# Pre-norm attention plus FP8 feed-forward in hand-synchronised Bass: reworked start-up credits, output-bias add on GpSimd, per-slot output semaphores and extra waits on reused scratch

A Trainium2 kernel in raw Bass, reviewed for correctness before it was run.

## The reference

~~~python
import numpy as np
import jax
import jax.numpy as jnp
def _softmax(x, axis=-1):
    return jax.nn.softmax(x, axis=axis)
def _gelu(x):
    return jax.nn.gelu(x, approximate=True)
def _silu(x):
    return jax.nn.silu(x)
def _sigmoid(x):
    return jax.nn.sigmoid(x)
def _layernorm(x, axis=-1, eps=1e-05):
    m = jnp.mean(x, axis=axis, keepdims=True)
    v = jnp.var(x, axis=axis, keepdims=True)
    return (x - m) / jnp.sqrt(v + eps)
def _scatter_add(tgt, idx, src, axis=0):
    return tgt.at[idx].add(src)
def _segment_sum(src, seg, n):
    return jax.ops.segment_sum(src, seg, n)
kernel_name = 'mk_seq_preln_d1_jaxref_r4_3aadac'
def setup_inputs(seed: int=0):
    np.random.seed(seed)
    _w = jnp.asarray
    def _L0_attn_setup():
        import jax, jax.numpy as jnp
        import numpy as np
        B, S, D = (4, 256, 512)
        H, G = (16, 2)
        HD = D // H
        def rotate_half(x):
            x1, x2 = (x[..., :x.shape[-1] // 2], x[..., x.shape[-1] // 2:])
            return jnp.concatenate([-x2, x1], axis=-1)
        key = jax.random.key(seed)
        ks = jax.random.split(key, 9)
        scale = 0.02
        return {'x': jax.random.normal(ks[0], (B, S, D), jnp.float32), 'wq': jax.random.normal(ks[1], (D, D), jnp.float32) * scale, 'bq': jnp.zeros((D,), jnp.float32), 'wk': jax.random.normal(ks[2], (D, G * HD), jnp.float32) * scale, 'bk': jnp.zeros((G * HD,), jnp.float32), 'wv': jax.random.normal(ks[3], (D, G * HD), jnp.float32) * scale, 'bv': jnp.zeros((G * HD,), jnp.float32), 'wo': jax.random.normal(ks[4], (D, D), jnp.float32) * scale, 'bo': jnp.zeros((D,), jnp.float32)}
    _L0_attn_in = _L0_attn_setup()
    def _L0_ffn_setup():
        import jax, jax.numpy as jnp
        import numpy as np
        E4M3_MAX = 448.0
        def _quant_e4m3(t):
            amax = jnp.max(jnp.abs(t)).astype(jnp.float32)
            scale = jnp.maximum(amax / E4M3_MAX, 1e-12)
            fp8 = (t.astype(jnp.float32) / scale).astype(jnp.float8_e4m3fn)
            return (fp8, scale)
        def _scaled_mm(a_fp8, b_fp8, sa, sb):
            acc = jnp.matmul(a_fp8.astype(jnp.float32), b_fp8.astype(jnp.float32))
            return (acc * (sa * sb)).astype(jnp.bfloat16)
        key = jax.random.key(seed)
        k1, k2 = jax.random.split(key)
        x = jax.random.normal(k1, (4, 512, 512), dtype=jnp.bfloat16)
        weight = (jax.random.normal(k2, (512, 512), dtype=jnp.bfloat16) * 0.02).astype(jnp.bfloat16)
        return {'x': x, 'weight': weight}
    _L0_ffn_in = _L0_ffn_setup()
    _d = {'L0_attn_x': _L0_attn_in['x'], 'L0_attn_wq': _L0_attn_in['wq'], 'L0_attn_bq': _L0_attn_in['bq'], 'L0_attn_wk': _L0_attn_in['wk'], 'L0_attn_bk': _L0_attn_in['bk'], 'L0_attn_wv': _L0_attn_in['wv'], 'L0_attn_bv': _L0_attn_in['bv'], 'L0_attn_wo': _L0_attn_in['wo'], 'L0_attn_bo': _L0_attn_in['bo'], 'L0_ffn_weight': _L0_ffn_in['weight']}
    _x0 = _d['L0_attn_x']
    _d['L0_attn_x'] = jax.random.normal(jax.random.fold_in(jax.random.key(seed), 1), (2, 2048, 512), dtype=_x0.dtype)
    del _x0
    return _d
def reference(L0_attn_x, L0_attn_wq, L0_attn_bq, L0_attn_wk, L0_attn_bk, L0_attn_wv, L0_attn_bv, L0_attn_wo, L0_attn_bo, L0_ffn_weight):
    def _L0_attn_ref(x, wq, bq, wk, bk, wv, bv, wo, bo):
        import jax, jax.numpy as jnp
        import numpy as np
        B, S, D = (4, 256, 512)
        H, G = (16, 2)
        HD = D // H
        def rotate_half(x):
            x1, x2 = (x[..., :x.shape[-1] // 2], x[..., x.shape[-1] // 2:])
            return jnp.concatenate([-x2, x1], axis=-1)
        b, s, d = x.shape
        hd = HD
        q = (x @ wq + bq).reshape(b, s, H, hd)
        k = (x @ wk + bk).reshape(b, s, G, hd)
        v = (x @ wv + bv).reshape(b, s, G, hd)
        inv_freq = 1.0 / 2500 ** (jnp.arange(0, hd, 2, dtype=jnp.float32) / hd)
        t = jnp.arange(s, dtype=jnp.float32)
        freqs = jnp.outer(t, inv_freq)
        freqs = jnp.concatenate([freqs, freqs], -1)
        sin = jnp.sin(freqs)[:, None, :]
        cos = jnp.cos(freqs)[:, None, :]
        q = q * cos + rotate_half(q) * sin
        q = q * hd ** (-0.5)
        k = k * cos + rotate_half(k) * sin
        reps = H // G
        k_exp = jnp.repeat(k, reps, axis=2)
        v_exp = jnp.repeat(v, reps, axis=2)
        scores = jnp.einsum('bqhd,bkhd->bhqk', q, k_exp) * hd ** (-0.5)
        attn = jax.nn.softmax(scores, axis=-1)
        out = jnp.einsum('bhqk,bkhd->bqhd', attn, v_exp).reshape(b, s, d)
        return out @ wo + bo
    def _L0_ffn_ref(x, weight):
        import jax, jax.numpy as jnp
        import numpy as np
        E4M3_MAX = 448.0
        def _quant_e4m3(t):
            amax = jnp.max(jnp.abs(t)).astype(jnp.float32)
            scale = jnp.maximum(amax / E4M3_MAX, 1e-12)
            fp8 = (t.astype(jnp.float32) / scale).astype(jnp.float8_e4m3fn)
            return (fp8, scale)
        def _scaled_mm(a_fp8, b_fp8, sa, sb):
            acc = jnp.matmul(a_fp8.astype(jnp.float32), b_fp8.astype(jnp.float32))
            return (acc * (sa * sb)).astype(jnp.bfloat16)
        w_fp8, w_scale = _quant_e4m3(weight)
        x2d = x.reshape(-1, x.shape[-1])
        x_fp8, x_scale = _quant_e4m3(x2d)
        out2d = _scaled_mm(x_fp8, w_fp8.T, x_scale, w_scale)
        return out2d.reshape(*x.shape[:-1], out2d.shape[-1])
    x = L0_attn_x
    x = x + _L0_attn_ref(_layernorm(x, axis=-1), L0_attn_wq, L0_attn_bq, L0_attn_wk, L0_attn_bk, L0_attn_wv, L0_attn_bv, L0_attn_wo, L0_attn_bo)
    x = x + _L0_ffn_ref(_layernorm(x, axis=-1), L0_ffn_weight)
    return x
_drawn_inputs = setup_inputs
def setup_inputs(seed=0):
    import zlib
    import numpy as np
    out = dict(_drawn_inputs(seed))
    spreads = {'L0_attn_bq': (0.0, 0.8),
     'L0_attn_bk': (0.0, 0.8),
     'L0_attn_bv': (0.0, 0.1),
     'L0_attn_bo': (0.0, 0.1)}
    factors = {'L0_attn_wq': 8.0, 'L0_attn_wk': 8.0, 'L0_attn_wv': 8.0}
    for name, (base, spread) in spreads.items():
        noise = np.random.default_rng([zlib.crc32(name.encode()), seed]).standard_normal(out[name].shape)
        drawn = base * np.exp(spread * noise) if base else spread * noise
        out[name] = jnp.asarray(drawn.astype(out[name].dtype))
    for name, factor in factors.items():
        out[name] = (out[name] * factor).astype(out[name].dtype)
    return out
~~~

## The kernel before

This version failed with a data race:

~~~text
RaceCondition: Single-core race (core 0)
READ(half) without proper synchronization with prior op WRITE(half) which is Pool instruction #13, but this READ is only synchronized with Pool instructions through #12.
Prior Instruction I-113 :  PL Memset out=[dt.float32@half_set:[[32, 1], [1, 1]]] mode=Const constant=3204448256  update:S[xn_turned]+=2
Current Instruction I-122 :  PL TensorTensor out=[dt.float32@mom_set:R[Pool_tmp_135][[256, 128], [1, 16]]] in=[dt.float32@mom_set:R[Pool_tmp_129][[256, 128], [1, 16]], dt.float32@half_set:[[32, 128], [1, 16]]] op=AluOpType.pow  update:S[rstd_ready]++1
~~~

~~~python
from contextlib import ExitStack, contextmanager
import numpy as np
import concourse.bass as bass
from concourse import mybir
F32 = mybir.dt.float32
F32R = mybir.dt.float32r
BF16 = mybir.dt.bfloat16
U32 = mybir.dt.uint32
ALU = mybir.AluOpType
ACT = mybir.ActivationFunctionType
AX = mybir.AxisListType
ds = bass.ds
P = 128
EPS = 1e-5
E4M3_MAX = 448.0
class Steps:
    def __init__(self, eng, sem):
        self.eng, self.sem, self.base, self.k = eng, sem, 0, 0
    def did(self, ins):
        ins.then_inc(self.sem, 1)
        self.k += 1
    def settle(self):
        self.eng.wait_ge(self.sem, self.base + self.k)
    @contextmanager
    def loop(self, count, per):
        base, k = self.base, self.k
        with self.eng.Fori(0, count) as i:
            self.base, self.k = base + k + i * per, 0
            yield i
            assert self.k == per, (self.k, per)
        self.base, self.k = base, k + count * per
def layer(nc, x, wq, bq, wk, bk, wv, bv, wo, bo, w_ffn, rope_cos, rope_sin, out):
    B, S, D = x.shape
    HD = rope_cos.shape[1]
    H, G = wq.shape[1] // HD, wk.shape[1] // HD
    KC = D // P
    NT = S // P
    T_ALL = B * NT
    QB = 512
    NQ = S // QB
    TQ = QB // P
    HG = H // G
    QUAD = P // HD
    NQUAD = HG // QUAD
    NC = S // P
    SUM = 4
    KVW = 2 * G * HD
    QKW = D + G * HD
    NR = QKW // HD
    SHIFT_ROW = 3 * HD
    SCALE = 1.0 / HD
    assert KC == 4 and QUAD == 4 and NQUAD == 2 and D == 512 and G == 2
    x_t = x.rearrange("b (t p) d -> p (b t) d", p=P)
    out_t = out.rearrange("b (t p) d -> (b t) p d", p=P)
    with ExitStack() as ctx:
        def sb(name, shape, dt):
            return ctx.enter_context(nc.sbuf_tensor(name, shape, dt))
        def psum(name, shape, dt):
            return ctx.enter_context(nc.psum_tensor(name, shape, dt))
        def sem(name):
            return ctx.enter_context(nc.semaphore(name))
        xs = sb("xs", [P, T_ALL, D], F32)
        w_in = sb("w_in", [P, KC, D + KVW], F32)
        w_out = sb("w_out", [P, KC, D], F32)
        w_ffn_rows = sb("w_ffn_rows", [P, KC, D], BF16)
        w_ffn_t = sb("w_ffn_t", [P, KC, D], BF16)
        b_in = sb("b_in", [P, D + KVW], F32)
        b_out = sb("b_out", [P, D], F32)
        cos_t = sb("cos_t", [P, NT, HD], F32)
        sin_t = sb("sin_t", [P, NT, HD], F32)
        ident = sb("ident", [P, P], F32)
        ident_bf = sb("ident_bf", [P, P], BF16)
        ones = sb("ones", [P, HD], F32)
        q_rot = sb("q_rot", [P, G * NT * HG * HD], F32)
        k_stack = sb("k_stack", [P, G, S], F32R)
        k_cur = sb("k_cur", [P, S], F32R)
        v_all = sb("v_all", [P, NT, G * HD], F32)
        v_cur = sb("v_cur", [P, NT, HD], F32)
        q_stack = sb("q_stack", [P, HG, QB], F32R)
        work = sb("work", [P, 6144], F32)
        recip = sb("recip", [P, QB], F32)
        neg_max = sb("neg_max", [P, SHIFT_ROW + 16], F32)
        stats = sb("stats", [P, T_ALL, 6], F32)
        mom = sb("mom", [P, 8, T_ALL], F32)
        amax = sb("amax", [P, 2, T_ALL], F32)
        half = sb("half", [P, T_ALL], F32)
        sc = sb("sc", [P, 16], F32)
        warm = sb("warm", [P, 2], F32)
        expo = work[:, 0:4096].rearrange("p (s n) -> p s n", s=4)
        sums = work[:, 4096:6144]
        xn = work[:, 0:1024].rearrange("p (u n) -> p u n", u=2)
        xnt = work[:, 1024:2048].rearrange("p (u k n) -> p u k n", u=2, k=KC)
        qk_raw = work[:, 2048:2048 + QKW]
        rot_a = work[:, 2624:2624 + QKW]
        rot_b = work[:, 3200:3200 + QKW]
        k_split = work[:, 4096:5120].rearrange("p (t g n) -> p t g n", t=4, g=G)
        q_split = work[:, 4096:6144].rearrange("p (u h n) -> p u h n", u=2, h=HG)
        att_tile = work[:, 0:1024].rearrange("p (u k n) -> p u k n", u=2, k=KC)
        y = work[:, 0:512]
        y_pow = work[:, 512:1024]
        y_sum = work[:, 3840:4352]
        y_q = work[:, 1024:1536].bitcast(BF16).rearrange("p (u n) -> p u n", u=2)
        y_t = work[:, 1792:2304].bitcast(BF16).rearrange("p (u k n) -> p u k n", u=2, k=KC)
        ffn_bf = work[:, 2304:2816].bitcast(BF16).rearrange("p (u n) -> p u n", u=2)
        final = work[:, 2816:3840].rearrange("p (u n) -> p u n", u=2)
        S_ps = [psum(f"s_ps{i}", [P, 2 * QB], F32) for i in range(2)]
        acc_ps = psum("acc_ps", [P, QB], F32)
        den_ps = psum("den_ps", [P, QB], F32)
        X_ps = [psum(f"x_ps{i}", [P, QB], F32) for i in range(2)]
        x_landed = sem("x_landed")
        w_landed = sem("w_landed")
        pool_step = sem("pool_step")
        dve_step = sem("dve_step")
        act_step = sem("act_step")
        consts_made = sem("consts_made")
        w_amax = sem("w_amax")
        w_amax_all = sem("w_amax_all")
        w_quantised = sem("w_quantised")
        w_turned = sem("w_turned")
        w_stored = sem("w_stored")
        var_ready = sem("var_ready")
        rstd_ready = sem("rstd_ready")
        norm_ready = sem("norm_ready")
        xn_ready = sem("xn_ready")
        xn_turned = sem("xn_turned")
        xnt_stored = sem("xnt_stored")
        projected = sem("projected")
        proj_read = sem("proj_read")
        tile_rotated = sem("tile_rotated")
        k_turned = sem("k_turned")
        k_stored = sem("k_stored")
        kv_current = sem("kv_current")
        q_parted = sem("q_parted")
        q_turned = sem("q_turned")
        q_stored = sem("q_stored")
        pre_scores = sem("pre_scores")
        pre_maxed = sem("pre_maxed")
        pre_turned = sem("pre_turned")
        neg_ready = sem("neg_ready")
        rows_ready = sem("rows_ready")
        shift_stored = sem("shift_stored")
        scores_ready = sem("scores_ready")
        exp_done = sem("exp_done")
        pv_done = sem("pv_done")
        adds_done = sem("adds_done")
        sums_used = sem("sums_used")
        acc_ready = sem("acc_ready")
        att_stored = sem("att_stored")
        att_copied = sem("att_copied")
        att_projected = sem("att_projected")
        res_added = sem("res_added")
        y_amax = sem("y_amax")
        y_amax_all = sem("y_amax_all")
        y_ready = sem("y_ready")
        y_turned = sem("y_turned")
        yt_stored = sem("yt_stored")
        ffn_done = sem("ffn_done")
        ffn_scaled = sem("ffn_scaled")
        final_ready = sem("final_ready")
        stats_done = sem("stats_done")
        stats2_done = sem("stats2_done")
        out_stored = sem("out_stored")
        block = ctx.enter_context(nc.Block())
        def exp_no(n, c, s):
            return n * (2 * NC) + (2 * c + s + 1)
        ADDS = 2 * (SUM - 1)
        def adds_no(n, c, s):
            return n * (NC // SUM * ADDS) + (c // SUM * ADDS + 2 * (c % SUM - 1) + s + 1)
        @block.sync
        def _(sp):
            def load_x(b):
                for c in range(4):
                    t = b * NT + c * (NT // 4)
                    sp.dma_start(xs[:, t:t + NT // 4, :], x_t[:, t:t + NT // 4, :]).then_inc(x_landed, 16)
            load_x(0)
            sp.dma_start(w_in[:, :, 0:D], wq.rearrange("(c p) n -> p c n", p=P)).then_inc(w_landed, 16)
            sp.dma_start(w_in[:, :, D:D + G * HD], wk.rearrange("(c p) n -> p c n", p=P)).then_inc(w_landed, 16)
            sp.dma_start(w_in[:, :, D + G * HD:D + KVW], wv.rearrange("(c p) n -> p c n", p=P)).then_inc(w_landed, 16)
            sp.dma_start(b_in[:, 0:D], bq.partition_broadcast(P)).then_inc(w_landed, 16)
            sp.dma_start(b_in[:, D:D + G * HD], bk.partition_broadcast(P)).then_inc(w_landed, 16)
            sp.dma_start(b_in[:, D + G * HD:D + KVW], bv.partition_broadcast(P)).then_inc(w_landed, 16)
            sp.dma_start(b_out[:], bo.partition_broadcast(P)).then_inc(w_landed, 16)
            sp.dma_start(cos_t[:], rope_cos.rearrange("(t p) n -> p t n", p=P)).then_inc(w_landed, 16)
            sp.dma_start(sin_t[:], rope_sin.rearrange("(t p) n -> p t n", p=P)).then_inc(w_landed, 16)
            sp.dma_start(w_ffn_rows[:], w_ffn.rearrange("(c p) n -> p c n", p=P)).then_inc(w_landed, 16)
            sp.dma_start(w_out[:], wo.rearrange("(c p) n -> p c n", p=P)).then_inc(w_landed, 16)
            sp.wait_ge(x_landed, 64)
            load_x(1)
            with sp.Fori(0, T_ALL // 2) as tp:
                for u in range(2):
                    sp.wait_ge(final_ready, tp * 2 + u + 3)
                    sp.dma_start(out_t[ds(tp * 2 + u, 1)].rearrange("a p d -> (a p) d"),
                                 final[:, u]).then_inc(out_stored, 16)
            sp.wait_ge(out_stored, 32 + 16 * T_ALL)
        W_ALL = 16 * 11
        @block.gpsimd
        def _(pool):
            step = Steps(pool, pool_step)
            step.did(pool.memset(ident[:], 0.0))
            step.did(pool.memset(half[:], -0.5))
            step.did(pool.memset(work[:, 4096:4096 + P], 1.0))
            step.settle()
            step.did(pool.affine_select(out=ident[:], in_=ident[:], compare_op=ALU.not_equal, fill=1.0,
                                        base=0, pattern=[[-1, P]], channel_multiplier=1))
            step.settle()
            pool.tensor_copy(ident_bf[:], ident[:]).then_inc(consts_made, 1)
            pool.wait_ge(w_amax, 1)
            pool.partition_all_reduce(sc[:, 1:2], sc[:, 0:1], P, bass.bass_isa.ReduceOp.max)\
                .then_inc(w_amax_all, 1)
            pool.memset(half[0:1, 0:1], -0.5).then_inc(xn_turned, 2)
            with pool.Fori(0, B) as b:
                pool.wait_ge(var_ready, b + 1)
                pool.tensor_tensor(mom[:, 2, ds(b * NT, NT)], mom[:, 1, ds(b * NT, NT)], half[:, 0:NT], ALU.pow)\
                    .then_inc(rstd_ready, 1)
                pool.wait_ge(rstd_ready, b + 1)
                pool.tensor_tensor(mom[:, 7, ds(b * NT, NT)], mom[:, 0, ds(b * NT, NT)],
                                   mom[:, 2, ds(b * NT, NT)], ALU.mult).then_inc(norm_ready, 1)
            pool.wait_ge(var_ready, B + 1)
            pool.tensor_tensor(mom[:, 2, :], mom[:, 1, :], half[:], ALU.pow).then_inc(rstd_ready, 1)
            pool.wait_ge(y_amax, 1)
            pool.partition_all_reduce(sc[:, 9:10], sc[:, 8:9], P, bass.bass_isa.ReduceOp.max)\
                .then_inc(y_amax_all, 1)
        @block.vector
        def _(dve):
            step = Steps(dve, dve_step)
            def quantise(dst):
                step.did(dve.tensor_scalar(y_pow.bitcast(U32), y.bitcast(U32), 0x7F800000, None, ALU.bitwise_and))
                step.settle()
                step.did(dve.tensor_scalar(y_pow, y_pow, 2.0 ** -6, 1.5 * 2.0 ** 20, ALU.max, ALU.mult))
                step.settle()
                step.did(dve.tensor_tensor(y_sum, y, y_pow, ALU.add))
                step.settle()
                return dve.tensor_tensor(dst, y_sum, y_pow, ALU.subtract)
            def scales(col):
                step.did(dve.tensor_scalar(sc[:, col + 1:col + 2], sc[:, col:col + 1], 1.0 / E4M3_MAX, 1e-12,
                                           ALU.mult, ALU.max))
                step.settle()
                step.did(dve.reciprocal(sc[:, col + 2:col + 3], sc[:, col + 1:col + 2]))
                step.settle()
            def moments(first, n):
                st = lambda k: stats[:, ds(first, n), k:k + 1].rearrange("p t a -> p (t a)")
                m = lambda k: mom[:, k, ds(first, n)]
                step.did(dve.tensor_tensor(m(0), st(1), st(4), ALU.add))
                step.did(dve.tensor_tensor(m(3), st(1), st(4), ALU.subtract))
                step.did(dve.tensor_tensor(m(4), st(2), st(5), ALU.add))
                step.settle()
                step.did(dve.tensor_scalar(m(0), m(0), -0.5, None, ALU.mult))
                step.did(dve.tensor_tensor(m(5), m(3), m(3), ALU.mult))
                step.did(dve.tensor_scalar(m(4), m(4), 1.0 / D, EPS, ALU.mult, ALU.add))
                step.settle()
                return dve.scalar_tensor_tensor(out=m(1), in0=m(5), scalar=0.25, in1=m(4),
                                                op0=ALU.mult, op1=ALU.add)
            dve.memset(ones[:], 1.0).then_inc(proj_read, 1)
            dve.memset(neg_max[:], 0.0).then_inc(att_stored, 1)
            dve.memset(warm[:, 0:1], 0.0).then_inc(res_added, 2)
            dve.memset(sc[:, 13:14], 0.0).then_inc(y_turned, 2)
            dve.memset(sc[:, 14:15], 0.0).then_inc(ffn_scaled, 2)
            dve.memset(sc[:, 15:16], 0.0).then_inc(final_ready, 2)
            dve.memset(recip[:], 0.0).then_inc(out_stored, 32)
            dve.memset(warm[:, 1:2], 0.0).then_inc(k_turned, 1)
            dve.memset(stats[:, 0, :], 0.0).then_inc(k_stored, 2)
            step.did(dve.memset(k_cur[SHIFT_ROW:P, :].bitcast(F32), 0.0))
            step.settle()
            step.did(dve.memset(k_cur[SHIFT_ROW:SHIFT_ROW + 1, :].bitcast(F32), 1.0))
            dve.wait_ge(w_landed, W_ALL)
            dve.tensor_reduce(sc[:, 0:1], w_ffn_rows[:].rearrange("p c n -> p (c n)"), AX.X, ALU.max,
                              apply_absolute_value=True).then_inc(w_amax, 1)
            dve.wait_ge(w_amax_all, 1)
            scales(1)
            for c in range(KC):
                if c >= 2:
                    dve.wait_ge(w_turned, c - 1)
                step.did(dve.tensor_scalar(y, w_ffn_rows[:, c, :], sc[:, 3:4], None, ALU.mult))
                step.settle()
                quantise(y_q[:, c % 2]).then_inc(w_quantised, 1)
                dve.wait_ge(w_quantised, c + 1)
            BATCH = 6 + 7 * NT + (G * NQ) * (TQ + NQUAD)
            def twice(a, h):
                return a[:, :, None, :].broadcast_to([P, h, 2, HD])
            with step.loop(B, BATCH) as b:
                with dve.Fori(0, NT) as t:
                    dve.wait_ge(x_landed, (b + 1) * 64)
                    dve.bn_stats(stats[:, ds(b * NT + t, 1), :].rearrange("p a k -> p (a k)"),
                                 xs[:, ds(b * NT + t, 1), :].rearrange("p a d -> p (a d)"))\
                        .then_inc(stats_done, 1)
                dve.wait_ge(stats_done, b * NT + NT)
                moments(b * NT, NT).then_inc(var_ready, 1)
                with step.loop(NT // 4, 4 * 7) as t4:
                  for tt in range(4):
                    t = t4 * 4 + tt
                    T = b * NT + t
                    dve.wait_ge(projected, T + 1)
                    step.did(dve.tensor_tensor(qk_raw, S_ps[1][:, 0:QKW], b_in[:, 0:QKW], ALU.add))
                    dve.tensor_tensor(v_all[:, ds(t, 1), :].rearrange("p a n -> p (a n)"),
                                      S_ps[1][:, QKW:D + KVW], b_in[:, QKW:D + KVW], ALU.add)\
                        .then_inc(proj_read, 1)
                    step.settle()
                    heads = lambda a: a.rearrange("p (h n) -> p h n", n=HD)
                    cos_b = cos_t[:, ds(t, 1), :].broadcast_to([P, NR, HD])
                    step.did(dve.tensor_tensor(heads(rot_a), heads(qk_raw), cos_b, ALU.mult))
                    for s in range(2):
                        h0, h1 = s * (HD // 2), (1 - s) * (HD // 2)
                        sin_b = sin_t[:, ds(t, 1), h0:h0 + HD // 2].broadcast_to([P, NR, HD // 2])
                        step.did(dve.tensor_tensor(heads(rot_b)[:, :, h0:h0 + HD // 2],
                                                   heads(qk_raw)[:, :, h1:h1 + HD // 2], sin_b, ALU.mult))
                    step.settle()
                    step.did(dve.tensor_tensor(
                        q_rot[:].rearrange("p (g t n) -> p g t n", g=G, t=NT)[:, :, ds(t, 1), :]
                        .rearrange("p g a n -> p g (a n)"),
                        rot_a[:, 0:D].rearrange("p (g n) -> p g n", g=G),
                        rot_b[:, 0:D].rearrange("p (g n) -> p g n", g=G), ALU.add))
                    step.did(dve.tensor_tensor(qk_raw[:, D:QKW], rot_a[:, D:QKW], rot_b[:, D:QKW], ALU.add))
                    step.settle()
                    ks = k_split[:, tt].rearrange("p g (r s n) -> p g r s n", r=2, s=2)
                    k_new = heads(qk_raw[:, D:QKW])
                    if tt == 0:
                        dve.wait_ge(k_turned, b * (NT // 4) + t4 + 1)
                    step.did(dve.tensor_copy(ks[:, :, :, 0, :].bitcast(F32R), twice(k_new, G)))
                    step.settle()
                    dve.tensor_tensor(ks[:, :, :, 1, :], twice(k_new, G), ks[:, :, :, 0, :], ALU.subtract)\
                        .then_inc(tile_rotated, 1)
                with step.loop(G * NQ, TQ + NQUAD) as f:
                    F = b * (G * NQ) + f
                    dve.wait_ge(att_stored, F * NQUAD + 1)
                    for tt in range(TQ):
                        u = tt % 2
                        qs = q_split[:, u].rearrange("p h (s r n) -> p h s r n", s=2, r=2)
                        q_new = q_rot[:, ds((f * TQ + tt) * (HG * HD), HG * HD)].rearrange("p (h n) -> p h n", h=HG)
                        if tt >= 2:
                            dve.wait_ge(q_turned, F * TQ + tt - 1)
                        step.did(dve.tensor_copy(qs[:, :, 0].bitcast(F32R), twice(q_new, HG)))
                        step.settle()
                        dve.tensor_tensor(qs[:, :, 1], twice(q_new, HG), qs[:, :, 0],
                                          ALU.subtract).then_inc(q_parted, 1)
                    with step.loop(NQUAD, 1) as i:
                        n = F * NQUAD + i
                        for c in range(NC):
                            for s in range(2):
                                dve.wait_ge(pre_scores, exp_no(n, c, s))
                                top = sums[:, s * 1024:s * 1024 + 1024]
                                if c == 0:
                                    if s == 0:
                                        dve.wait_ge(q_turned, F * TQ + TQ)
                                    dve.tensor_copy(top, S_ps[s][:]).then_inc(pre_maxed, 1)
                                else:
                                    dve.wait_ge(pre_maxed, exp_no(n, c - 1, s))
                                    dve.tensor_tensor(top, S_ps[s][:], top, ALU.max).then_inc(pre_maxed, 1)
                        dve.wait_ge(pre_turned, n + 1)
                        for s in range(2):
                            dve.tensor_reduce(neg_max[:, SHIFT_ROW + 8 * s:SHIFT_ROW + 8 * s + 8],
                                              S_ps[s][:].rearrange("p (e n) -> p e n", e=8), AX.X, ALU.max,
                                              negate=True).then_inc(neg_ready, 1)
                        for c in range(NC):
                            if c % SUM == 0:
                                continue
                            for s in range(2):
                                add = sums[:, s * 1024:s * 1024 + 1024]
                                dve.wait_ge(exp_done, exp_no(n, c, s))
                                if c % SUM == 1:
                                    if c // SUM:
                                        dve.wait_ge(sums_used, n * (NC // SUM - 1) + c // SUM)
                                    a = expo[:, (2 * (c - 1) + s) % 4]
                                else:
                                    dve.wait_ge(adds_done, adds_no(n, c - 1, s))
                                    a = add
                                dve.tensor_tensor(add, a, expo[:, (2 * c + s) % 4], ALU.add)\
                                    .then_inc(adds_done, 1)
                        dve.wait_ge(acc_ready, n + 1)
                        step.did(dve.reciprocal(recip[:], den_ps[:]))
                        step.settle()
                        dve.tensor_tensor(q_rot[:, ds((f * NQUAD + i) * QB, QB)], acc_ps[:], recip[:], ALU.mult)\
                            .then_inc(att_stored, 1)
                with dve.Fori(0, NT // 2) as tp:
                    for u in range(2):
                        T = b * NT + tp * 2 + u
                        tile = lambda: xs[:, ds(T, 1), :].rearrange("p a d -> p (a d)")
                        dve.wait_ge(att_projected, T + 3)
                        dve.tensor_tensor(tile(), X_ps[u][:], tile(), ALU.add).then_inc(res_added, 1)
                        dve.wait_ge(res_added, T + 3)
                        dve.bn_stats(stats[:, ds(T, 1), :].rearrange("p a k -> p (a k)"), tile()).then_inc(stats2_done, 1)
                        dve.tensor_reduce(amax[:, 0, ds(T, 1)], tile(), AX.X, ALU.max).then_inc(stats2_done, 1)
                        dve.tensor_reduce(amax[:, 1, ds(T, 1)], tile(), AX.X, ALU.min).then_inc(stats2_done, 1)
            dve.wait_ge(stats2_done, 3 * T_ALL)
            moments(0, T_ALL).then_inc(var_ready, 1)
            dve.wait_ge(var_ready, B + 1)
            for k in range(2):
                step.did(dve.tensor_tensor(amax[:, k, :], amax[:, k, :], mom[:, 0, :], ALU.add))
            dve.wait_ge(rstd_ready, B + 1)
            step.settle()
            for k in range(2):
                step.did(dve.tensor_tensor(amax[:, k, :], amax[:, k, :], mom[:, 2, :], ALU.mult))
            step.settle()
            dve.tensor_reduce(sc[:, 8:9], amax[:].rearrange("p k t -> p (k t)"), AX.X, ALU.max,
                              apply_absolute_value=True).then_inc(y_amax, 1)
            dve.wait_ge(y_amax_all, 1)
            scales(9)
            step.did(dve.tensor_tensor(sc[:, 12:13], sc[:, 10:11], sc[:, 2:3], ALU.mult))
            step.did(dve.tensor_scalar(mom[:, 6, :], mom[:, 2, :], sc[:, 11:12], None, ALU.mult))
            step.settle()
            with step.loop(T_ALL // 2, 2 * 4) as tp:
                for u in range(2):
                    T = tp * 2 + u
                    tile = lambda: xs[:, ds(T, 1), :].rearrange("p a d -> p (a d)")
                    step.did(dve.tensor_scalar(y, tile(), mom[:, 0, ds(T, 1)], mom[:, 6, ds(T, 1)],
                                               ALU.add, ALU.mult))
                    step.settle()
                    dve.wait_ge(y_turned, T + 1)
                    quantise(y_q[:, u]).then_inc(y_ready, 1)
                    dve.wait_ge(y_ready, T + 1)
                    dve.wait_ge(ffn_scaled, T + 3)
                    dve.wait_ge(out_stored, T * 16 + 16)
                    dve.tensor_tensor(final[:, u], tile(), ffn_bf[:, u], ALU.add).then_inc(final_ready, 1)
        @block.scalar
        def _(act):
            step = Steps(act, act_step)
            act.wait_ge(res_added, 2)
            step.did(act.activation(warm[:, 0:1], warm[:, 0:1], ACT.Exp))
            step.settle()
            act.activation(warm[:, 0:1], warm[:, 0:1], ACT.Copy).then_inc(att_projected, 2)
            for c in range(KC):
                act.wait_ge(w_turned, c + 1)
                act.activation(w_ffn_t[:, :, c * P:(c + 1) * P],
                               X_ps[c % 2][:].bitcast(BF16)[:, 0:D].rearrange("p (k n) -> p k n", k=KC),
                               ACT.Copy).then_inc(w_stored, 1)
            with act.Fori(0, B) as b:
                with act.Fori(0, NT // 4) as t4:
                    act.wait_ge(norm_ready, b + 1)
                    act.wait_ge(att_stored, b * (G * NQ * NQUAD) + 1)
                    act.wait_ge(res_added, b * NT + 1)
                    for tt in range(4):
                        u = tt % 2
                        T = b * NT + t4 * 4 + tt
                        act.wait_ge(xn_turned, T + 1)
                        act.activation(xn[:, u], xs[:, ds(T, 1), :].rearrange("p a d -> p (a d)"), ACT.Identity,
                                       bias=mom[:, 7, ds(T, 1)], scale=mom[:, 2, ds(T, 1)]).then_inc(xn_ready, 1)
                        act.wait_ge(xn_turned, b * NT + t4 * 4 + tt + 3)
                        act.activation(xnt[:, u].rearrange("p k n -> p (k n)"), S_ps[0][:, u * D:(u + 1) * D],
                                       ACT.Copy).then_inc(xnt_stored, 1)
                    act.wait_ge(k_turned, b * (NT // 4) + t4 + 2)
                    for u in range(2):
                        act.activation(
                            k_stack[:, :, ds(t4 * QB + u * 2 * P, 2 * P)].rearrange("p g (t n) -> p t g n", t=2),
                            X_ps[u][:].rearrange("p (t g n) -> p t g n", t=2, g=G), ACT.Copy)\
                            .then_inc(k_stored, 1)
                with act.Fori(0, G) as g:
                    act.wait_ge(k_stored, (b + 1) * (NT // 2) + 2)
                    act.wait_ge(proj_read, (b + 1) * NT + 1)
                    act.wait_ge(att_stored, (b * G + g) * (NQ * NQUAD) + 1)
                    act.activation(k_cur[0:SHIFT_ROW, :],
                                   k_stack[0:SHIFT_ROW, ds(g, 1), :].rearrange("p a n -> p (a n)").bitcast(F32),
                                   ACT.Copy).then_inc(kv_current, 1)
                    act.activation(v_cur[:], v_all[:, :, ds(g * HD, HD)], ACT.Copy).then_inc(kv_current, 1)
                    with act.Fori(0, NQ) as qb:
                        F = (b * G + g) * NQ + qb
                        for tt in range(TQ):
                            act.wait_ge(q_turned, F * TQ + tt + 1)
                            act.activation(q_stack[:, :, tt * P:(tt + 1) * P],
                                           S_ps[tt % 2][:].rearrange("p (h n) -> p h n", h=HG), ACT.Copy)\
                                .then_inc(q_stored, 1)
                        with act.Fori(0, NQUAD) as i:
                            n = F * NQUAD + i
                            act.wait_ge(rows_ready, n + 1)
                            for s in range(2):
                                act.activation(
                                    q_stack[SHIFT_ROW:SHIFT_ROW + 1, ds(i * QUAD + 2 * s, 2), :]
                                    .rearrange("p h n -> p (h n)"),
                                    S_ps[s][SHIFT_ROW:SHIFT_ROW + 1, :], ACT.Copy).then_inc(shift_stored, 1)
                            for c in range(NC):
                                for s in range(2):
                                    act.wait_ge(scores_ready, exp_no(n, c, s))
                                    if c >= 2:
                                        act.wait_ge(pv_done, n * NC + c - 1)
                                        m = c - 2 if (c - 2) % SUM else c - 1
                                        act.wait_ge(adds_done, adds_no(n, m, s))
                                    act.activation(expo[:, (2 * c + s) % 4], S_ps[s][:], ACT.Exp, scale=SCALE)\
                                        .then_inc(exp_done, 1)
                act.wait_ge(att_stored, (b + 1) * (G * NQ * NQUAD) + 1)
                with act.Fori(0, NQ) as qb:
                    for tt in range(TQ):
                        T = b * NT + qb * TQ + tt
                        act.wait_ge(att_projected, T + 1)
                        act.activation(
                            att_tile[:, tt % 2].rearrange("p (g i) n -> p g i n", g=G),
                            q_rot[:].rearrange("p (g q i n) -> p g q i n", g=G, q=NQ, i=NQUAD)
                            [:, :, ds(qb, 1), :, tt * P:(tt + 1) * P].rearrange("p g a i n -> p g (a i) n"),
                            ACT.Copy).then_inc(att_copied, 1)
            with act.Fori(0, T_ALL // 2) as tp:
                for u in range(2):
                    T = tp * 2 + u
                    act.wait_ge(y_turned, T + 3)
                    act.activation(y_t[:, u].rearrange("p k n -> p (k n)"), S_ps[u][:].bitcast(BF16)[:, 0:D],
                                   ACT.Copy).then_inc(yt_stored, 1)
                    act.wait_ge(ffn_done, T + 1)
                    act.wait_ge(final_ready, T + 1)
                    act.activation(ffn_bf[:, u], X_ps[u][:], ACT.Copy, scale=sc[:, 12:13]).then_inc(ffn_scaled, 1)
        @block.tensor
        def _(pe):
            pe.wait_ge(consts_made, 1)
            for c in range(KC):
                pe.wait_ge(w_quantised, c + 1)
                if c >= 2:
                    pe.wait_ge(w_stored, c - 1)
                for k in range(KC):
                    mm = pe.transpose(X_ps[c % 2][:].bitcast(BF16)[:, k * P:(k + 1) * P],
                                      y_q[:, c % 2, k * P:(k + 1) * P], ident_bf[:])
                mm.then_inc(w_turned, 1)
            pe.wait_ge(w_landed, W_ALL)
            with pe.Fori(0, B) as b:
                with pe.Fori(0, NT // 4) as t4:
                    for tt in range(4):
                        u = tt % 2
                        T = b * NT + t4 * 4 + tt
                        pe.wait_ge(xn_ready, T + 1)
                        for k in range(KC):
                            mm = pe.transpose(S_ps[0][:, u * D + k * P:u * D + (k + 1) * P],
                                              xn[:, u, k * P:(k + 1) * P], ident[:])
                        mm.then_inc(xn_turned, 1)
                        pe.wait_ge(xnt_stored, T + 1)
                        pe.wait_ge(proj_read, T + 1)
                        for k in range(KC):
                            pe.matmul(S_ps[1][:, 0:D], xnt[:, u, k, :], w_in[:, k, 0:D],
                                      start=(k == 0), stop=(k == KC - 1))
                            mm = pe.matmul(S_ps[1][:, D:D + KVW], xnt[:, u, k, :], w_in[:, k, D:D + KVW],
                                           start=(k == 0), stop=(k == KC - 1))
                        mm.then_inc(projected, 1)
                    pe.wait_ge(tile_rotated, b * NT + t4 * 4 + 4)
                    pe.wait_ge(k_stored, b * (NT // 2) + t4 * 2 + 2)
                    for t in range(4):
                        for g in range(G):
                            e = (t % 2) * G + g
                            mm = pe.transpose(X_ps[t // 2][:, e * P:(e + 1) * P], k_split[:, t, g, :], ident[:])
                    mm.then_inc(k_turned, 1)
                with pe.Fori(0, G) as g, pe.Fori(0, NQ) as qb:
                    F = (b * G + g) * NQ + qb
                    for tt in range(TQ):
                        u = tt % 2
                        pe.wait_ge(q_parted, F * TQ + tt + 1)
                        if tt >= 2:
                            pe.wait_ge(q_stored, F * TQ + tt - 1)
                        for h in range(HG):
                            mm = pe.transpose(S_ps[u][:, h * P:(h + 1) * P], q_split[:, u, h, :], ident[:])
                        mm.then_inc(q_turned, 1)
                    pe.wait_ge(q_stored, F * TQ + TQ)
                    with pe.Fori(0, NQUAD) as i:
                        n = F * NQUAD + i
                        def scores(c, rows, free, ready):
                            for s in range(2):
                                if c:
                                    pe.wait_ge(free, exp_no(n, c - 1, s))
                                for j in range(2):
                                    mm = pe.matmul(S_ps[s][:, j * QB:(j + 1) * QB],
                                                   k_cur[0:rows, c * P:(c + 1) * P],
                                                   q_stack[0:rows, ds(i * QUAD + 2 * s + j, 1), :]
                                                   .rearrange("p a n -> p (a n)"), start=True, stop=True)
                                mm.then_inc(ready, 1)
                        def weigh(c):
                            pe.wait_ge(exp_done, exp_no(n, c, 1))
                            if c == 0:
                                pe.wait_ge(att_stored, n + 1)
                            for j in range(QUAD):
                                mm = pe.matmul(acc_ps[j * HD:(j + 1) * HD, :], v_cur[:, c, :],
                                               expo[:, (2 * c + j // 2) % 4, j % 2 * QB:(j % 2 + 1) * QB],
                                               start=(c == 0), stop=(c == NC - 1), tile_position=(0, j * HD))
                            mm.then_inc(pv_done, 1)
                        def count(e):
                            pe.wait_ge(adds_done, adds_no(n, e * SUM + SUM - 1, 1))
                            for j in range(QUAD):
                                mm = pe.matmul(den_ps[j * HD:(j + 1) * HD, :], ones[:],
                                               sums[:, j * QB:(j + 1) * QB],
                                               start=(e == 0), stop=(e == NC // SUM - 1), tile_position=(0, j * HD))
                            return mm
                        pe.wait_ge(kv_current, (b * G + g) * 2 + 2)
                        for c in range(NC):
                            scores(c, SHIFT_ROW, pre_maxed, pre_scores)
                        pe.wait_ge(pre_maxed, exp_no(n, NC - 1, 1))
                        for e in range(16):
                            mm = pe.transpose(S_ps[e // 8][:, e % 8 * P:(e % 8 + 1) * P],
                                              sums[:, e * P:(e + 1) * P], ident[:])
                        mm.then_inc(pre_turned, 1)
                        pe.wait_ge(neg_ready, n * 2 + 2)
                        for e in range(16):
                            mm = pe.transpose(S_ps[e // 8][0:SHIFT_ROW + 1, e % 8 * P:(e % 8 + 1) * P],
                                              neg_max[:, e:e + SHIFT_ROW + 1], ident[:])
                        mm.then_inc(rows_ready, 1)
                        pe.wait_ge(shift_stored, n * 2 + 2)
                        for c in range(NC):
                            scores(c, P, exp_done, scores_ready)
                            if c:
                                weigh(c - 1)
                            if c >= SUM + 1 and c % SUM == 1:
                                count(c // SUM - 1).then_inc(sums_used, 1)
                        weigh(NC - 1)
                        count(NC // SUM - 1).then_inc(acc_ready, 1)
                with pe.Fori(0, NT // 2) as tp:
                    for u in range(2):
                        T = b * NT + tp * 2 + u
                        pe.wait_ge(att_copied, T + 1)
                        pe.wait_ge(res_added, T + 1)
                        for k in range(KC):
                            mm = pe.matmul(X_ps[u][:], att_tile[:, u, k, :], w_out[:, k, :],
                                           start=(k == 0), stop=(k == KC - 1))
                        mm.then_inc(att_projected, 1)
            with pe.Fori(0, T_ALL // 2) as tp:
                for u in range(2):
                    T = tp * 2 + u
                    pe.wait_ge(y_ready, T + 1)
                    for k in range(KC):
                        mm = pe.transpose(S_ps[u][:].bitcast(BF16)[:, k * P:(k + 1) * P],
                                          y_q[:, u, k * P:(k + 1) * P], ident_bf[:])
                    mm.then_inc(y_turned, 1)
                    pe.wait_ge(yt_stored, T + 1)
                    pe.wait_ge(ffn_scaled, T + 1)
                    for k in range(KC):
                        mm = pe.matmul(X_ps[u][:], y_t[:, u, k, :], w_ffn_t[:, k, :],
                                       start=(k == 0), stop=(k == KC - 1))
                    mm.then_inc(ffn_done, 1)
def kernel(**inputs):
    import concourse.bacc as bacc
    from concourse.bass_utils import run_bass_kernel_spmd
    names = ["L0_attn_x", "L0_attn_wq", "L0_attn_bq", "L0_attn_wk", "L0_attn_bk", "L0_attn_wv",
             "L0_attn_bv", "L0_attn_wo", "L0_attn_bo", "L0_ffn_weight"]
    arrays = {n: np.ascontiguousarray(inputs[n]) for n in names}
    seq, hd = arrays["L0_attn_x"].shape[1], 32
    inv_freq = np.float32(1.0) / (2500.0 ** (np.arange(0, hd, 2) / hd)).astype(np.float32)
    angle = np.outer(np.arange(seq, dtype=np.float32), inv_freq).astype(np.float32).astype(np.float64)
    arrays["rope_cos"] = np.concatenate([np.cos(angle), np.cos(angle)], -1).astype(np.float32)
    arrays["rope_sin"] = np.concatenate([-np.sin(angle), np.sin(angle)], -1).astype(np.float32)
    nc = bacc.Bacc("TRN2", target_bir_lowering=False, num_devices=1)
    args = [nc.dram_tensor(n, a.shape, mybir.dt.from_np(a.dtype), kind="ExternalInput").ap()
            for n, a in arrays.items()]
    shape = arrays["L0_attn_x"].shape
    result = nc.dram_tensor("result", shape, F32, kind="ExternalOutput").ap()
    layer(nc, *args, result)
    r = run_bass_kernel_spmd(nc, [arrays], core_ids=[0])
    return r.results[0]["result"]
~~~

## The change

The version replaces start-up memsets that touched live buffers with memsets into a private `spare` tile, so that credits for the pipeline semaphores disturb nothing. It adds the missing output-projection bias by having GpSimd add `b_out` into each `xs` tile once the normalised copy has been taken. Output stores get one semaphore per staging slot. Further waits order the reuse of `qk_raw` and of the scratch shared by `k_split`, `q_split` and `sums`.

~~~diff
--- before.py
+++ after.py
@@ -84,9 +84,9 @@
         mom = sb("mom", [P, 8, T_ALL], F32)
         amax = sb("amax", [P, 2, T_ALL], F32)
         half = sb("half", [P, T_ALL], F32)
         sc = sb("sc", [P, 16], F32)
-        warm = sb("warm", [P, 2], F32)
+        spare = sb("spare", [P, 16], F32)
         expo = work[:, 0:4096].rearrange("p (s n) -> p s n", s=4)
         sums = work[:, 4096:6144]
         xn = work[:, 0:1024].rearrange("p (u n) -> p u n", u=2)
         xnt = work[:, 1024:2048].rearrange("p (u k n) -> p u k n", u=2, k=KC)
@@ -120,8 +120,9 @@
         w_stored = sem("w_stored")
         var_ready = sem("var_ready")
         rstd_ready = sem("rstd_ready")
         norm_ready = sem("norm_ready")
+        bias_added = sem("bias_added")
         xn_ready = sem("xn_ready")
         xn_turned = sem("xn_turned")
         xnt_stored = sem("xnt_stored")
         projected = sem("projected")
@@ -158,9 +159,10 @@
         ffn_scaled = sem("ffn_scaled")
         final_ready = sem("final_ready")
         stats_done = sem("stats_done")
         stats2_done = sem("stats2_done")
-        out_stored = sem("out_stored")
+        out_stored = [sem(f"out_stored{u}") for u in range(2)]
+        W_ALL = 16 * 11
         block = ctx.enter_context(nc.Block())
         def exp_no(n, c, s):
             return n * (2 * NC) + (2 * c + s + 1)
         ADDS = 2 * (SUM - 1)
@@ -189,11 +191,11 @@
             with sp.Fori(0, T_ALL // 2) as tp:
                 for u in range(2):
                     sp.wait_ge(final_ready, tp * 2 + u + 3)
                     sp.dma_start(out_t[ds(tp * 2 + u, 1)].rearrange("a p d -> (a p) d"),
-                                 final[:, u]).then_inc(out_stored, 16)
-            sp.wait_ge(out_stored, 32 + 16 * T_ALL)
-        W_ALL = 16 * 11
+                                 final[:, u]).then_inc(out_stored[u], 16)
+            for u in range(2):
+                sp.wait_ge(out_stored[u], 16 + 16 * (T_ALL // 2))
         @block.gpsimd
         def _(pool):
             step = Steps(pool, pool_step)
             step.did(pool.memset(ident[:], 0.0))
@@ -203,19 +205,23 @@
             step.did(pool.affine_select(out=ident[:], in_=ident[:], compare_op=ALU.not_equal, fill=1.0,
                                         base=0, pattern=[[-1, P]], channel_multiplier=1))
             step.settle()
             pool.tensor_copy(ident_bf[:], ident[:]).then_inc(consts_made, 1)
+            pool.wait_ge(w_landed, W_ALL)
             pool.wait_ge(w_amax, 1)
             pool.partition_all_reduce(sc[:, 1:2], sc[:, 0:1], P, bass.bass_isa.ReduceOp.max)\
                 .then_inc(w_amax_all, 1)
-            pool.memset(half[0:1, 0:1], -0.5).then_inc(xn_turned, 2)
             with pool.Fori(0, B) as b:
                 pool.wait_ge(var_ready, b + 1)
                 pool.tensor_tensor(mom[:, 2, ds(b * NT, NT)], mom[:, 1, ds(b * NT, NT)], half[:, 0:NT], ALU.pow)\
                     .then_inc(rstd_ready, 1)
                 pool.wait_ge(rstd_ready, b + 1)
                 pool.tensor_tensor(mom[:, 7, ds(b * NT, NT)], mom[:, 0, ds(b * NT, NT)],
                                    mom[:, 2, ds(b * NT, NT)], ALU.mult).then_inc(norm_ready, 1)
+                with pool.Fori(0, NT) as t:
+                    pool.wait_ge(xn_ready, b * NT + t + 1)
+                    tile = xs[:, ds(b * NT + t, 1), :].rearrange("p a d -> p (a d)")
+                    pool.tensor_tensor(tile, tile, b_out[:], ALU.add).then_inc(bias_added, 1)
             pool.wait_ge(var_ready, B + 1)
             pool.tensor_tensor(mom[:, 2, :], mom[:, 1, :], half[:], ALU.pow).then_inc(rstd_ready, 1)
             pool.wait_ge(y_amax, 1)
             pool.partition_all_reduce(sc[:, 9:10], sc[:, 8:9], P, bass.bass_isa.ReduceOp.max)\
@@ -249,17 +255,15 @@
                 step.did(dve.tensor_scalar(m(4), m(4), 1.0 / D, EPS, ALU.mult, ALU.add))
                 step.settle()
                 return dve.scalar_tensor_tensor(out=m(1), in0=m(5), scalar=0.25, in1=m(4),
                                                 op0=ALU.mult, op1=ALU.add)
-            dve.memset(ones[:], 1.0).then_inc(proj_read, 1)
-            dve.memset(neg_max[:], 0.0).then_inc(att_stored, 1)
-            dve.memset(warm[:, 0:1], 0.0).then_inc(res_added, 2)
-            dve.memset(sc[:, 13:14], 0.0).then_inc(y_turned, 2)
-            dve.memset(sc[:, 14:15], 0.0).then_inc(ffn_scaled, 2)
-            dve.memset(sc[:, 15:16], 0.0).then_inc(final_ready, 2)
-            dve.memset(recip[:], 0.0).then_inc(out_stored, 32)
-            dve.memset(warm[:, 1:2], 0.0).then_inc(k_turned, 1)
-            dve.memset(stats[:, 0, :], 0.0).then_inc(k_stored, 2)
+            for k, (signal, n) in enumerate([
+                    (proj_read, 1), (att_stored, 1), (res_added, 2), (xn_turned, 2), (y_turned, 2),
+                    (ffn_scaled, 2), (final_ready, 2), (out_stored[0], 16), (out_stored[1], 16), (k_turned, 1), (k_stored, 2),
+                    (att_projected, 2)]):
+                dve.memset(spare[:, k:k + 1], 0.0).then_inc(signal, n)
+            step.did(dve.memset(ones[:], 1.0))
+            step.did(dve.memset(neg_max[:], 0.0))
             step.did(dve.memset(k_cur[SHIFT_ROW:P, :].bitcast(F32), 0.0))
             step.settle()
             step.did(dve.memset(k_cur[SHIFT_ROW:SHIFT_ROW + 1, :].bitcast(F32), 1.0))
             dve.wait_ge(w_landed, W_ALL)
@@ -318,11 +322,13 @@
                     step.did(dve.tensor_copy(ks[:, :, :, 0, :].bitcast(F32R), twice(k_new, G)))
                     step.settle()
                     dve.tensor_tensor(ks[:, :, :, 1, :], twice(k_new, G), ks[:, :, :, 0, :], ALU.subtract)\
                         .then_inc(tile_rotated, 1)
+                    dve.wait_ge(tile_rotated, T + 1)
                 with step.loop(G * NQ, TQ + NQUAD) as f:
                     F = b * (G * NQ) + f
                     dve.wait_ge(att_stored, F * NQUAD + 1)
+                    dve.wait_ge(k_turned, (b + 1) * (NT // 4) + 1)
                     for tt in range(TQ):
                         u = tt % 2
                         qs = q_split[:, u].rearrange("p h (s r n) -> p h s r n", s=2, r=2)
                         q_new = q_rot[:, ds((f * TQ + tt) * (HG * HD), HG * HD)].rearrange("p (h n) -> p h n", h=HG)
@@ -374,8 +380,9 @@
                     for u in range(2):
                         T = b * NT + tp * 2 + u
                         tile = lambda: xs[:, ds(T, 1), :].rearrange("p a d -> p (a d)")
                         dve.wait_ge(att_projected, T + 3)
+                        dve.wait_ge(bias_added, T + 1)
                         dve.tensor_tensor(tile(), X_ps[u][:], tile(), ALU.add).then_inc(res_added, 1)
                         dve.wait_ge(res_added, T + 3)
                         dve.bn_stats(stats[:, ds(T, 1), :].rearrange("p a k -> p (a k)"), tile()).then_inc(stats2_done, 1)
                         dve.tensor_reduce(amax[:, 0, ds(T, 1)], tile(), AX.X, ALU.max).then_inc(stats2_done, 1)
@@ -407,17 +414,14 @@
                     dve.wait_ge(y_turned, T + 1)
                     quantise(y_q[:, u]).then_inc(y_ready, 1)
                     dve.wait_ge(y_ready, T + 1)
                     dve.wait_ge(ffn_scaled, T + 3)
-                    dve.wait_ge(out_stored, T * 16 + 16)
+                    dve.wait_ge(out_stored[u], tp * 16 + 16)
                     dve.tensor_tensor(final[:, u], tile(), ffn_bf[:, u], ALU.add).then_inc(final_ready, 1)
         @block.scalar
         def _(act):
-            step = Steps(act, act_step)
-            act.wait_ge(res_added, 2)
-            step.did(act.activation(warm[:, 0:1], warm[:, 0:1], ACT.Exp))
-            step.settle()
-            act.activation(warm[:, 0:1], warm[:, 0:1], ACT.Copy).then_inc(att_projected, 2)
+            act.wait_ge(proj_read, 1)
+            act.activation(spare[:, 15:16], spare[:, 0:1], ACT.Exp).then_inc(act_step, 1)
             for c in range(KC):
                 act.wait_ge(w_turned, c + 1)
                 act.activation(w_ffn_t[:, :, c * P:(c + 1) * P],
                                X_ps[c % 2][:].bitcast(BF16)[:, 0:D].rearrange("p (k n) -> p k n", k=KC),
@@ -539,9 +543,8 @@
                             pe.wait_ge(q_stored, F * TQ + tt - 1)
                         for h in range(HG):
                             mm = pe.transpose(S_ps[u][:, h * P:(h + 1) * P], q_split[:, u, h, :], ident[:])
                         mm.then_inc(q_turned, 1)
-                    pe.wait_ge(q_stored, F * TQ + TQ)
                     with pe.Fori(0, NQUAD) as i:
                         n = F * NQUAD + i
                         def scores(c, rows, free, ready):
                             for s in range(2):
@@ -568,8 +571,9 @@
                                 mm = pe.matmul(den_ps[j * HD:(j + 1) * HD, :], ones[:],
                                                sums[:, j * QB:(j + 1) * QB],
                                                start=(e == 0), stop=(e == NC // SUM - 1), tile_position=(0, j * HD))
                             return mm
+                        pe.wait_ge(q_stored, F * TQ + TQ)
                         pe.wait_ge(kv_current, (b * G + g) * 2 + 2)
                         for c in range(NC):
                             scores(c, SHIFT_ROW, pre_maxed, pre_scores)
                         pe.wait_ge(pre_maxed, exp_no(n, NC - 1, 1))
~~~

## The check

The check is the build for the chip, then a run in the instruction-level simulator with its race detector on. The run must end, and the outputs must be finite and agree with the reference within bounds. The ways it can end:

A. it passes
B. a data race: two accesses to the same memory (SBUF, PSUM or DRAM) that nothing orders, a PSUM bank conflict among them
C. a semaphore race: a wait that different increments can meet, or an increment or clear that is not ordered with a wait and can change what the wait sees
D. deadlock or hang: instructions wait on each other for ever, whether the build finds the cycle, the simulator stops, or the run times out
E. NaN or inf turns up in an output or on the way
F. wrong values: finite, but they differ from the reference by more than the check allows
G. a read of memory that was never written or still holds another tile's data, or an access out of bounds
H. the build refuses the kernel: no space, an operand or instruction that the hardware rules do not allow, or a check of the builder such as low-precision accumulation
I. the chip stops the program with an error

## The review, before the run

The sizes are B=2, NT=16, T_ALL=32, NQ=4, NQUAD=2 and NC=16, so n runs from 0 to 31.

**The reported race.** The Pool memset of `half[0:1, 0:1]` is gone. The only write to `half` precedes `step.settle()`, so the `pow` read is ordered. `xn_turned` now gets its 2 credits from a DVE memset of `spare`.

**Credits shared by two engines.** The second incrementer must be ordered after the credit.
- `xn_turned`: ACT waits for 1 before the first `xn_ready`, and PE increments only after that.
- `att_projected`: ACT waits for 1 before `att_copied`, which PE needs.
- `k_turned`: PE follows `tile_rotated`, which DVE raises after its credits.
- `k_stored`: PE waits for 2 before the transposes that ACT then reads.
- `y_turned` and `ffn_scaled`: both follow `y_ready`.
- `out_stored[u]`: the first DMA follows `final_ready` reaching 3 + u.

**Output slots.** DVE waits `out_stored[u] >= tp*16 + 16`. It cannot release DMA tp+1 on a slot before DMA tp has landed, so one DMA per semaphore is in flight. The last wait is 16 + 16·16 = 272, which matches.

**Bias.** Pool waits `w_landed` (11 DMAs, 176) and `xn_ready >= b*NT + t + 1` before writing `xs`. ACT's read of that tile raises `xn_ready`. DVE's `bn_stats` read is covered by `var_ready`. The residual add waits `bias_added >= T + 1`. LayerNorm uses x before the bias, as the reference does.

**Scratch at 4096:6144.**
- `k_split` to `q_split`: the new wait `k_turned >= (b+1)*4 + 1` covers all four PE turns of the batch plus the credit.
- `q_split` to `sums`: DVE waits `q_turned >= F*TQ + TQ`.
- `sums` to the next `q_split`: `acc_ready` follows the last `count`.
- `qk_raw` across tiles: the new `tile_rotated` wait covers the last read.

**Scratch at 0:4096.** Slot (2c+s)%4 of `expo` is rewritten at c+2. ACT waits `pv_done >= n*16 + c - 1` and the matching `adds_done`. When (c-2)%4 is 0, the reader is the add at c-1, which `m` selects. The first slots of each n are covered by `rows_ready`, since PE's final `count` waited for the last adds. Batch 1's `xn` follows `norm_ready` 2, which follows all batch-0 residual adds.

**Counts.** `sums_used` gets 3 per n, at c = 5, 9 and 13, matching n·3 + c//4. Adds are 24 per n. Steps per batch are 6 + 7·16 + 8·6, equal to `BATCH`.

**Deadlock.** The add at c=5 waits for `count(0)`, which needs adds through c=3 and `weigh(4)`. Neither depends on the add at c=5. Pool's wait on all 16 `xn_ready` precedes its wait for the next `var_ready`, so there is no cycle.

**PSUM.** The tensors fill eight banks. The QKV projection's 512 and 128 columns fall in different banks. The four accumulators in `acc_ps` and `den_ps` sit in separate quadrants, so, as the Trainium skill's "PSUM — Partial Sum Buffer" page states, one start flag does not clear another quadrant's bits. Engine handovers on `S_ps` and `X_ps` all pass through waits. `acc_ps` is rewritten only after `att_stored >= n + 1`.

**Uninitialised reads.** `k_cur` rows 96 to 127 and `neg_max` are memset and settled. `recip` and `stats` lost their memsets but are written before being read.

**Space.** About 211,008 of about 212,800 bytes per partition are used; `spare` adds 56 over `warm`.

**Numerics.** The split f32r scores keep three product terms, and the shift row subtracts the row maximum. The scale 1/32 equals hd^-0.5 twice. The magic-number rounding gives three mantissa bits with a 2^-9 floor. Multiplying by a reciprocal instead of dividing can flip a few FP8 ties, with small effect.

**Least trusted place.** The long reuse chains through `work` in the attention loop deserve the least trust. The earlier run stopped before attention, so only reading supports them. A second doubt is crediting a DMA semaphore from a memset: the skill's "DMA: Bandwidth & Descriptors" page advises a dedicated semaphore that is zero at first DMA use. The order is sound here.

Chances: A 0.68, B 0.12, C 0.05, D 0.03, E 0.01, F 0.06, G 0.01, H 0.03, I 0.01.

Forecast: A

## The result

The version passed the check.

## Why

The earlier run decides the first point. Its tool message sets `READ(half)` against a Pool memset that updates `S[xn_turned]+=2`. In the old code that was `pool.memset(half[0:1, 0:1], -0.5).then_inc(xn_turned, 2)`. No Pool wait stood for that memset, and `pow` read `half` soon after.

Now `half` is written only by `step.did(pool.memset(half[:], -0.5))`, ahead of `step.settle()`. All start-up credits come from memsets of separate `spare` columns 0 to 11. ACT waits `proj_read >= 1` before reading column 0, and writes column 15. A credit on a live buffer could have brought the same report back.

**Scratch at 4096:6144.** For b=0, f=0, DVE waits `att_stored >= F*NQUAD + 1`, which is 1 and is met by the credit alone. That says nothing about PE, whose last four-tile group may still be transposing `k_split`. The new `dve.wait_ge(k_turned, (b + 1) * (NT // 4) + 1)` asks for 5, the credit plus four PE turns. A threshold of 4 would leave the last turn unordered. After that, `q_turned >= F*TQ + TQ` covers `q_split` before `sums` is written, and `acc_ready` covers PE's last read of `sums`.

**Output slots.** With one semaphore, DVE waited `T*16 + 16` over a credit of 32. That count stands for T-1 stores, but increments from the other slot's store could help reach it. Now each slot waits `out_stored[u] >= tp*16 + 16` over a credit of 16. That is exactly tp stores, and no later store on that semaphore has been issued. The final wait is 16 + 16·16 = 272.

**Bias.** `b_out` was loaded before but never added, while the set-up draws `L0_attn_bo` with spread 0.1. Pool now adds it in place after `xn_ready >= b*NT + t + 1`, so ACT has already read the bare x. DVE's `bn_stats` reads come before `var_ready`. The residual add waits `bias_added >= T + 1`. Adding earlier would put the bias into the first LayerNorm; dropping the last wait would leave Pool and DVE unordered on `xs`.

**Credits met by two engines.** Each second incrementer is placed after the credit. PE raises `xn_turned` only after `xn_ready`, and ACT raises that only after seeing `xn_turned >= 1`. ACT raises `k_stored` only after PE's turn, which follows PE's wait on the credit of 2.

**PSUM handover.** PE's first `k_stored >= 2` is met by the credit, so it does not protect `X_ps` from ACT's last weight copies. PE's earlier `xnt_stored` waits do: ACT raises that semaphore later in its program than `w_stored`.

**Not settled.** The pass covers all the edits together, and no run leaves one out. Whether the detector would have objected without the `tile_rotated` wait, the moved `q_stored` wait or Pool's own `w_landed` wait is not run. Pool's `w_landed` wait looks redundant, since DVE raises `w_amax` only after the same wait. How close the values come to the bounds is not shown.

## On a chip

No chip run is shown. The code gives `out_stored[u]` a credit of 16 from a memset before its first DMA, while the Trainium skill's "DMA: Bandwidth & Descriptors" page asks for a dedicated DMA semaphore that is 0 at first use; the simulator accepted this, and whether the chip does is open.

## The review in hindsight

The forecast was right. The deciding step was to count credits apart from real increments. Its line "the new wait `k_turned >= (b+1)*4 + 1` covers all four PE turns of the batch plus the credit" and the 272 for the output semaphores are both checks of that kind. It also found that the only remaining write of `half` comes before the settle, which closes the one fault a run had shown.

One step was thin: "Engine handovers on `S_ps` and `X_ps` all pass through waits" quotes no line. The first `k_stored` wait is met by the credit, so that wait alone would not order PE's K transposes after ACT's weight copies. The order comes from `pe.wait_ge(xnt_stored, T + 1)` and ACT's program order. The conclusion stood, but this handover deserved to be written out.

## What to carry to other kernels

Where a semaphore starts with a credit, work out which waits the credit alone meets; on the first trip those waits order the waiter only after the credit's own instruction and what precedes it, so if another engine used the buffer earlier, another line must protect it. Take credits from instructions on memory that nothing else uses, as the reported race on `half` shows. Where two DMAs in flight share a semaphore, increments from one can fill a count meant for the other, so give each slot its own, and check that no DMA relies on its count before the earlier one on that semaphore has landed. A credit on a DMA semaphore stays in doubt for the chip, as said above.
